# A change to a kernel

A Trainium2 kernel in raw Bass. Each change is traced through the code before it is run; then its result is given, and at the end why.

## The inputs

From the reference program:

~~~python
kernel_name = 'mk_flamingo_gated_d2_seqx_r4_74d05b'
~~~

The reference program's inputs, by name, type and shape:

~~~text
x: float32 [8, 256, 256]
ctx_512: float32 [8, 120, 128]
g_xattn: float32 [2]
g_ffn: float32 [2]
L0_xattn_Wq: float32 [256, 256]
L0_xattn_bq: float32 [256]
L0_xattn_Wk: float32 [128, 256]
L0_xattn_bk: float32 [256]
L0_xattn_Wv: float32 [128, 256]
L0_xattn_bv: float32 [256]
L0_ffn_gate_w: float32 [12, 256]
L0_ffn_expert_bias: float32 [12]
L0_ffn_w1: float32 [8, 512, 256]
L0_ffn_w2: float32 [8, 256, 512]
L1_xattn_Wq: float32 [256, 256]
L1_xattn_bq: float32 [256]
L1_xattn_Wk: float32 [128, 256]
L1_xattn_bk: float32 [256]
L1_xattn_Wv: float32 [128, 256]
L1_xattn_bv: float32 [256]
L1_xattn_Wo: float32 [256, 256]
L1_xattn_bo: float32 [256]
L1_ffn_weight: float32 [256, 256]
L1_ffn_bias: float32 [256]
~~~

## The kernel

This version passes the check below. Parts that the changes do not touch are left out, as marked.

~~~python
import itertools
from contextlib import ExitStack
import concourse.bass as bass
import numpy as np
from concourse import mybir
ALU = mybir.AluOpType
ACT = mybir.ActivationFunctionType
AX = mybir.AxisListType.X
F32, F32R, BF16, F16, I32 = (mybir.dt.float32, mybir.dt.float32r, mybir.dt.bfloat16, mybir.dt.float16,
                             mybir.dt.int32)
P = 128
B, S, D = 8, 256, 256
LK = 120
U = S // P
TILES = B * U
# ... lines 16 to 19 left out
E_ALL, E_FFN, FF = 12, 8, 512
# ... lines 21 to 26 left out
BLOCKS = 2 * TILES + E_FFN - 1
PAIRS = (BLOCKS + 1) // 2
# ... lines 29 to 37 left out
class Chain:
    def __init__(self, eng, sem, tick):
        self.eng, self.sem, self.tick, self.n, self.seen = eng, sem, tick, 0, 0
    def mark(self, ins):
        ins.then_inc(self.sem, 1)
        self.n = self.n + 1
        self.seen += 1
    def settle(self):
        self.eng.wait_ge(self.sem, self.n)
# ... lines 47 to 57 left out
def build(nc, x, ctxT, wq0T, wk0, wv0, bq0, bk0, bv0, gateT, gbias, wmoe, wq1, wk1, wv1, wo1,
          bq1, bk1, bv1, bo1, wfT, bf, gains, c_ident, c_tri, c_count, c_token, c_head, out):
    ctx = ExitStack()
    with ctx:
# ... lines 62 to 67 left out
        bank = [two[i // 2][:, i % 2 * 512:i % 2 * 512 + 512] for i in range(8)]
# ... lines 69 to 82 left out
        slot_i = sb("slot_i", [P, BLOCKS], I32)
        goal_i = sb("goal_i", [P, BLOCKS], I32)
# ... lines 85 to 99 left out
        wf_sb = sb("wf_sb", [P, C * D])
        red = sb("red", [P, 16])
# ... lines 102 to 130 left out
        before = sb("before", [P, E_FFN, E_FFN], F32, con)
# ... lines 132 to 174 left out
        cols_are = sb("cols_are", [P, BLOCKS, 2], F16, rt)
        onerow = sb("onerow", [P, 2, 4, P, 2], F16, rt)
        onecol = sb("onecol", [P, TILES, BLOCKS, 2], F16, rt)
        tokcol = sb("tokcol", [P, TILES, BLOCKS, 2], F16, rt)
        cmp = sb("cmp", [P, BLOCKS + 4, E_FFN - 1], F32, rt)
        blk = sb("blk", [P, BLOCKS + 4], F32, rt)
        blks = sb("blks", [P, 2, PAIRS], F32, rt)
        spare = sb("spare", [P, 2], F32, rt)
        second = sb("second", [P, BLOCKS], F32, rt)
        unused = sb("unused", [P, BLOCKS], F32, rt)
# ... lines 185 to 250 left out
        (ctx_in, gate_in, con_in, wk_in, wq_in, wv_in, id_in, cst_in, wf_in, l1_in) = sems(
            "ctx_in gate_in con_in wk_in wq_in wv_in id_in cst_in wf_in l1_in")
        (set_up, gain_ok, act_tick, dve_tick, pool_tick, dve_own, pool_own) = sems(
            "set_up gain_ok act_tick dve_tick pool_tick dve_own pool_own")
# ... lines 255 to 266 left out
        (pairs_ok, rank_done, dif_ok, ex_ok, onerow_ok, onerow_used, slots_done, slots_kept, blocks_kept, goals_kept, iota_ok, zeroed) = sems(
            "pairs_ok rank_done dif_ok ex_ok onerow_ok onerow_used slots_done slots_kept blocks_kept goals_kept iota_ok "
# ... lines 269 to 279 left out
        (red_ok, red_done, scale_ok, scale2_ok, one2_ok, sxn_ok, wf8_ok, ym_ok, yf_ok, yt_ok, y8_done, y8T_ok, acc_done,
         zf_ok, of_ok) = sems(
            "red_ok red_done scale_ok scale2_ok one2_ok sxn_ok wf8_ok ym_ok yf_ok yt_ok y8_done y8T_ok acc_done zf_ok "
# ... lines 283 to 291 left out
        def live(i, k, n):
            return not isinstance(i, int) or 0 <= 2 * i + k + n < BLOCKS
# ... lines 294 to 353 left out
        def _(sp):
# ... lines 355 to 380 left out
            sp.dma_start(wf_sb[:], wfT).then_inc(wf_in, 16)
# ... lines 382 to 390 left out
            sp.wait_ge(y_done, BLOCKS)
            sp.dma_start(bf_sb[:], bf.partition_broadcast(3)).then_inc(wf_in, 16)
            for k in range(2):
                sp.wait_ge(y_stored[k], 16 * ((BLOCKS + 1 - k) // 2))
            y_b = y_d[1:1 + 2 * TILES * P, :].rearrange("(k b p u) n -> b p k (u n)", k=2, p=P, u=U)
            for u, sem_of in ((0, y_half), (1, y_here[0])):
                sp.dma_start(yg[:, 0, :, u, :], y_b[0][:, :, u * D:(u + 1) * D]).then_inc(sem_of, 16)
            for b in range(1, B):
                wait(sp, x2_ok, 2 * (b - 1))
                sp.dma_start(yg[:, b % 2].rearrange("p k u n -> p k (u n)"), y_b[b]).then_inc(y_here[b % 2], 16)
            out_b = out.rearrange("(b p u) n -> p b (u n)", p=P, u=U)
            for b in range(B):
                sp.wait_ge(of_ok, b + 1)
                sp.dma_start(out_b[:, b:b + 1, :], of[:, b % 4:b % 4 + 1, :]).then_inc(stored[b % 4], 16)
            for k in range(4):
                sp.wait_ge(stored[k], 16 * (B // 4))
        @block.gpsimd
        def _(pool):
            pool.dma_start(ident[:], c_ident).then_inc(id_in, 16)
            pool.dma_start(gains_sb[:], gains.partition_broadcast(P)).then_inc(cst_in, 16)
            pool.dma_start(tri[:], c_tri).then_inc(cst_in, 16)
            pool.dma_start(count[:], c_count).then_inc(cst_in, 16)
            pool.dma_start(token[:], c_token).then_inc(cst_in, 16)
            pool.dma_start(kmask[:], c_head).then_inc(cst_in, 16)
            pool.memset(half[:], -0.5)
            pool.memset(mean0[:], EPS)
            pool.memset(mean1[:], EPS)
            pool.memset(v0[:, :, VP:VP + 1], 1.0)
            pool.memset(gate_sb[:, :, E_ALL:GATES], 0.0)
            pool.memset(unit[:, 0:1], 1.0)
            pool.memset(unit[:, 1:2], -1.0)
            pool.memset(ones[:], 1.0).then_inc(set_up, 1)
            pool.memset(wh[:, E_FFN * WE - ZEROS:].bitcast(F32), 0.0).then_inc(set_up, 1)
            pool.wait_ge(set_up, 1)
            own = Chain(pool, pool_own, pool_tick)
            def root0(k):
                lo, hi = ROOTS0[k]
                pool.wait_ge(var0_ok, hi)
                own.mark(pool.tensor_tensor(rstd0[:, lo:hi, :], var0[:, lo:hi, :], half[:, 0:hi - lo, :], ALU.pow))
                own.settle()
                pool.tensor_tensor(std0[:, lo:hi, :], var0[:, lo:hi, :], rstd0[:, lo:hi, :], ALU.mult).then_inc(rstd0_ok, 1)
            def root1(k):
                lo, hi = ROOTS1[k]
                pool.wait_ge(var1_ok, hi)
                t, n = slice(U * lo, U * hi), U * (hi - lo)
                rstd, less = x3[:, t, D], x3[:, t, D + 1]
                own.mark(pool.tensor_tensor(rstd, var1[:].rearrange("p b u -> p (b u)")[:, t], half[:].rearrange("p b u -> p (b u)")[:, 0:n], ALU.pow))
                own.settle()
                pool.tensor_tensor(less, less1[:].rearrange("p b u -> p (b u)")[:, t], rstd, ALU.mult).then_inc(rstd1_ok, 1)
            def low(n):
                pool.wait_ge(split_h, n + 1)
                c = cols(n, CHUNK)
                pool.tensor_tensor(wl[:, c], wl[:, c].bitcast(F32), wh[:, c], ALU.subtract).then_inc(split_l, 1)
            def lows(lo, hi):
                for n in range(lo, hi):
                    low(n)
            root0(0)
            root0(1)
            lows(0, 4)
            root0(2)
            lows(4, 6)
            root0(3)
            low(6)
            root1(0)
            lows(7, 10)
            root1(1)
            lows(10, 12)
            root1(2)
            lows(12, 14)
            root1(3)
            low(14)
            root1(4)
# ... lines 463 to 470 stand in the diff
            def gather(n):
                wait(pool, xq_ok, n - 1)
                pool.indirect_dma_start(xg[:, n % 2, :], None, xn_d, bass.IndirectOffsetOnAxis(
                    ap=slot_i[:, n:n + 1], axis=0)).then_inc(gathered[n % 2], 16)
            def scatter(n):
                pool.wait_ge(y_kept, n + 1)
                pool.indirect_dma_start(y_d, bass.IndirectOffsetOnAxis(ap=goal_i[:, n:n + 1], axis=0),
                                        y_sb[:, n % 2, :], None).then_inc(y_stored[n % 2], 16)
            for n in range(4):
                gather(n)
            lows(24, 26)
            gather(4)
            low(26)
            gather(5)
            low(27)
            pool.wait_ge(goals_kept, 1)
            pool.wait_ge(zeroed, 16 * ZERO_LOADS)
            for n in range(BLOCKS):
                if n + AHEAD < BLOCKS:
                    gather(n + AHEAD)
                scatter(n)
            def inverse(rstd_t, var_t, less_t, out_sem):
                own.mark(pool.tensor_tensor(rstd_t, var_t, half[:, 0, :], ALU.pow))
                own.settle()
                pool.tensor_tensor(less_t, less_t, rstd_t, ALU.mult).then_inc(out_sem, 1)
            def root2(b):
                pool.wait_ge(var2_ok, b + 1)
                inverse(rstd2[:, b % 2, :], var2[:, b % 2, :], less2[:, b % 2, :], rstd2_ok)
            def root3(b):
                pool.wait_ge(var3_ok, b + 1)
                if b < B - 1:
                    inverse(rstd3[:, b % 2, :], var3[:, b % 2, :], less3[:, b % 2, :], rstd3_ok)
                else:
                    pool.tensor_tensor(rstd3[:, b % 2, :], var3[:, b % 2, :], half[:, 0, :], ALU.pow).then_inc(rstd3_ok, 1)
            def split_keys(b):
                wait(pool, know_ok, b)
                own.mark(pool.tensor_copy(kpart[:, 0].bitcast(F32R), kt1[:, cols(b, C * LK)]))
                own.settle()
                pool.tensor_tensor(kpart[:, 1], kt1[:, cols(b, C * LK)], kpart[:, 0], ALU.subtract).then_inc(kp_ok, 1)
            def values_of(b):
                wait(pool, pv_done2, 4 * (b - 2))
                pool.tensor_copy(vnow[:, b % 3, :, 0:DK],
                                 v1[:, cols(b, D)].rearrange("p (h d) -> p h d", d=DK)).then_inc(v_ok, 1)
            pool.wait_ge(y_done, BLOCKS)
            split_keys(0)
            pool.memset(vnow[:, :, :, DK + 1:2 * DK], 0.0)
            pool.memset(vnow[:, :, :, DK:DK + 1], 1.0)
            values_of(0)
            pool.wait_ge(dve_half, 1)
            pool.tensor_tensor(rstd2[:, 0, 0:1], var2[:, 0, 0:1], half[:, 0, 0:1], ALU.pow).then_inc(pool_half, 1)
            pool.wait_ge(var2_ok, 1)
            own.mark(pool.tensor_tensor(rstd2[:, 0, 1:2], var2[:, 0, 1:2], half[:, 0, 0:1], ALU.pow))
            own.settle()
            pool.tensor_tensor(less2[:, 0, 1:2], less2[:, 0, 1:2], rstd2[:, 0, 1:2], ALU.mult).then_inc(rstd2_ok, 1)
            for t in range(1, B + 4):
                if 0 <= t - 4:
                    root3(t - 4)
                if t < B:
                    split_keys(t)
                    root2(t)
                    values_of(t)
        @block.scalar
        def _(act):
            for dst, src in ((wk0_sb, wk0), (bk0_sb, bk0)):
                act.dma_start(dst[:], src).then_inc(wk_in, 16)
# ... lines 536 to 658 left out
            nc.scalar.activation(cols_are[:], count[:, 0:BLOCKS].unsqueeze(2).to_broadcast([P, BLOCKS, 2]), ACT.Copy,
                                 scale=float(P))
# ... lines 661 to 705 left out
            def slot(i, k):
                if live(i, k, 4):
                    xh_of(*ahead_of(i, k, 4))
                if live(i, k, 5):
                    norm_of(*ahead_of(i, k, 5))
                if live(i, k, 3):
                    th_of(*ahead_of(i, k, 3))
                if live(i, k, 0):
                    keep_y(i, k)
                if live(i, k, 2):
                    gh_of(*ahead_of(i, k, 2))
            def pair(i):
                slot(i, 0)
                slot(i, 1)
# ... lines 720 to 722 left out
            slot(-2, 1)
            for i in range(-1, 1):
                pair(i)
            with act.Fori(1, PAIRS - 3) as i:
                pair(i)
            for i in range(PAIRS - 3, PAIRS):
                pair(i)
# ... lines 730 to 854 left out
            def scaled_up(b):
# ... lines 856 to 858 left out
                nc.scalar.activation(ym[:, b % 4, :], xn_sb[:, cols(b, U * D)], ACT.Abs,
                                     scale=red[:, 12:13]).then_inc(ym_ok, 1)
# ... lines 861 to 864 left out
            def rescale(b):
                act.wait_ge(acc_done, b + 1)
                wait(act, of_ok, b - 1)
                nc.scalar.activation(zf[:, b % 2, :], bank[4 + b % 4][:], ACT.Copy, scale=red[:, 13:14]).then_inc(zf_ok, 1)
# ... lines 869 to 895 left out
        def _(dve):
            own = Chain(dve, dve_own, dve_tick)
            def tile_of(b, u):
                return x_tile(2 * b + u)
            def spreads(b, stat_t, mean_t):
                for u in range(U):
                    ins = dve.bn_stats(stat_t[:, u, :], tile_of(b, u))
                own.mark(ins)
                own.settle()
                for u in range(U):
                    ins = dve.bn_aggr(mean_t[:, b, u, 0:2], stat_t[:, u, :])
                own.mark(ins)
                own.settle()
            def stats0(b):
                x_here(dve, b)
                spreads(b, stat0, mean0)
                dve.tensor_reduce(var0[:, b, :], mean0[:, b, :, 1:3], AX, ALU.add).then_inc(var0_ok, 1)
            def sum_queries():
                dve.wait_ge(wq_in, 32)
                own.mark(dve.tensor_reduce(wsum[:], wq0_sb[:], AX, ALU.add))
                own.settle()
                own.mark(dve.tensor_scalar(wless[:], wsum[:], -1.0 / D, None, ALU.mult))
                own.settle()
# ... lines 919 to 930 left out
            def values_by_gate():
                dve.wait_ge(wvg_done, 1)
                own.mark(dve.tensor_scalar(bvg[:, D:VP], bank[4][:, E_ALL:2 * E_ALL], gain[:, 0:1], None, ALU.mult))
                dve.tensor_scalar(vg[:, D:VP], bank[4][:, 0:E_ALL], gain[:, 0:1], None, ALU.mult).then_inc(vg_ok, 1)
                own.settle()
# ... lines 936 to 946 left out
            def max0_of(b):
# ... lines 948 to 950 left out
                own.mark(dve.tensor_reduce(lowest[:, b % 2, :], at[:, :, 0:LK], AX, ALU.max, negate=True))
                dve.tensor_copy(xgate[:, b], at[:, :, LK:KP])
                own.settle()
# ... lines 954 to 957 left out
            def add_x1(b):
                dve.wait_ge(pv_done, b + 1)
                at = two[1][:].rearrange("p (u n) -> p u n", u=U)
                own.mark(dve.reciprocal(rsum[:], at[:, :, VP]))
                own.settle()
# ... lines 963 to 969 left out
            def stats1(b):
                dve.wait_ge(x1_done, b + 1)
                spreads(b, stat1, mean1)
                dve.tensor_reduce(less1[:, b, :], mean1[:, b, :, 0:1], AX, ALU.max, negate=True)
                dve.tensor_reduce(var1[:, b, :], mean1[:, b, :, 1:3], AX, ALU.add).then_inc(var1_ok, 1)
            dve.wait_ge(set_up, 1)
            def then(ins):
                own.mark(ins)
                own.settle()
# ... lines 979 to 988 left out
            def highest(k, src):
                then(dve.tensor_reduce(top[:, k], src, AX, ALU.max))
            def mark_highest(k, src):
                then(dve.tensor_tensor(marked, src, wide(top[:, k], E_ALL), ALU.is_equal))
                then(dve.scalar_tensor_tensor(marked, marked, -64.0, over(count[:, 0:E_ALL], TILES), ALU.mult, ALU.add))
            def keep_first(k):
                then(dve.tensor_reduce(pick[:], marked, AX, ALU.min))
                then(dve.tensor_tensor(hot[:, k], marked, wide(pick[:], E_ALL), ALU.is_equal))
# ... lines 997 to 1009 left out
            dve.tensor_tensor(before[:], over(count[:, 0:E_FFN], E_FFN), wide(count[:, 0:E_FFN], E_FFN), ALU.is_lt)
# ... lines 1011 to 1023 left out
            max0_of(3)
            copy_v0(3)
            stats1(1)
            add_x1(2)
            max0_of(4)
            copy_v0(4)
            stats1(2)
            add_x1(3)
            max0_of(5)
            copy_v0(5)
            stats1(3)
            add_x1(4)
            max0_of(6)
            copy_v0(6)
            stats1(4)
            add_x1(5)
            max0_of(7)
            copy_v0(7)
            add_x1(6)
            stats1(5)
            add_x1(7)
            stats1(6)
            stats1(7)
            logits_of(0, B - 1)
            logits_of(B - 1, B)
            dve.memset(pairs[:, TILES, :], 0.0)
            highest(0, logits)
            mark_highest(0, logits)
            keep_first(0)
            leave()
            highest(1, logits)
            mark_highest(1, logits)
            keep_first(1)
            dve.tensor_tensor(pairs[:, 0:TILES], hot[:, 0, :, 0:E_FFN], hot[:, 1, :, 0:E_FFN], ALU.add).then_inc(pairs_ok, 1)
            dve.tensor_tensor(dif[:], top[:, 1, :], top[:, 0, :], ALU.subtract).then_inc(dif_ok, 1)
            then(dve.tensor_reduce(valid[:].rearrange("p k t -> p (k t)"),
                                   hot[:].rearrange("p k t e -> p (k t) e")[:, :, 0:E_FFN], AX, ALU.add))
            dve.tensor_scalar(prod[:, :, :, E_FFN], valid[:], -1.0, -float(FAR), ALU.add, ALU.mult)
            dve.wait_ge(rank_done, 1)
            ranks = bank[2][:, 0:P].rearrange("p (t e) -> p t e", e=E_FFN)
            then(dve.tensor_scalar(rows_up[:], bank[2][:, P:P + E_FFN], HALF_BLOCK, BLOCK_UP, ALU.add, ALU.add))
            then(dve.tensor_scalar(rows_up[:], rows_up[:], BLOCK_UP + P, None, ALU.max))
            then(dve.scalar_tensor_tensor(ahead[:], over(rows_up[:], E_FFN), -BLOCK_UP, before[:], ALU.add, ALU.mult))
            then(dve.tensor_reduce(first[:], ahead[:], AX, ALU.add))
            then(dve.tensor_tensor(place[:], over(first[:], TILES), ranks, ALU.add))
            then(dve.tensor_tensor(prod[:, :, :, 0:E_FFN], hot[:, :, :, 0:E_FFN],
                                   place[:].unsqueeze(1).to_broadcast([P, 2, TILES, E_FFN]), ALU.mult))
            then(dve.tensor_reduce(pos[:], prod[:].rearrange("p k t e -> p (k t) e"), AX, ALU.add))
            then(dve.tensor_scalar(up[:], pos[:], -HALF_BLOCK, BLOCK_UP, ALU.add, ALU.add))
            dve.tensor_scalar(col[:].rearrange("p t k -> p (t k)"), up[:], -BLOCK_UP, None, ALU.add)
            then(dve.scalar_tensor_tensor(row[:].rearrange("p t k -> p (t k)"), up[:], -BLOCK_UP, pos[:], ALU.add,
                                          ALU.subtract))
            def by_two(ap, n, m):
                return ap.unsqueeze(2).to_broadcast([P, n, m, 2])
            dve.wait_ge(iota_ok, 1)
            then(dve.tensor_tensor(onecol[:], cols_are[:].unsqueeze(1).to_broadcast([P, TILES, BLOCKS, 2]),
                                   by_two(col[:], TILES, BLOCKS), ALU.is_equal))
            then(dve.tensor_tensor(tokcol[:], onecol[:], by_two(token16[:], TILES, BLOCKS), ALU.mult))
            for n in range(4):
                wait(dve, onerow_used, n - 1)
                dve.tensor_tensor(onerow[:, n % 2], rows_are[:].unsqueeze(1).to_broadcast([P, 4, P, 2]),
                                  by_two(row[:, 4 * n:4 * n + 4], 4, P), ALU.is_equal).then_inc(onerow_ok, 1)
            dve.wait_ge(xn_stored, 16 * B)
            dve.tensor_scalar(spare[:], token[:, 0:2], 2.0 * TILES * P + 1.0, None, ALU.add)
            then(dve.scalar_tensor_tensor(cmp[:], over(first[:, 1:E_FFN], BLOCKS + 4), 1.0 / P,
                                          wide(count[:, 0:BLOCKS + 4], E_FFN - 1), ALU.mult, ALU.is_le))
# ... lines 1090 to 1098 stand in the diff
                                               float(E_FFN ** (k + 1)), blks[:, k - 1, :] if k else blk[:, 0:BLOCKS:2],
                                               ALU.mult, ALU.add)
# ... lines 1101 to 1119 stand in the diff
                    then(dve.tensor_scalar(dif[:], ex[:], 1.0, None, ALU.add))
                    then(dve.reciprocal(wgt[:, 0, :], dif[:]))
                    then(dve.tensor_tensor(wgt[:, 1, :], wgt[:, 0, :], ex[:], ALU.mult))
                    then(dve.tensor_tensor(wval[:], wgt[:], valid[:], ALU.mult))
                elif part == 1:
                    then(dve.tensor_scalar(cw[:], wval[:].rearrange("p k t -> p (k t)"), gain[:, 1:2], 0.5, ALU.mult, ALU.mult))
                    then(dve.tensor_tensor(wgt[:], wgt[:], wval[:], ALU.subtract))
                    then(dve.tensor_tensor(cz[:], wgt[:, 0, :], wgt[:, 1, :], ALU.add))
                    then(dve.tensor_scalar(cz[:], cz[:], gain[:, 1:2], None, ALU.mult))
                else:
                    dve.tensor_tensor(add_x[:], cz[:], x3[:, :, D + 1], ALU.mult)
                    then(dve.tensor_tensor(keep_x[:], cz[:], x3[:, :, D], ALU.mult))
                    then(dve.tensor_scalar(keep_x[:], keep_x[:], 1.0, None, ALU.add))
            def scale_of_wf():
                own.settle()
                then(dve.tensor_scalar(red[:, 3:4], red[:, 3:4], 1e-12, None, ALU.max))
                then(dve.reciprocal(red[:, 5:6], red[:, 3:4]))
                then(dve.tensor_scalar(red[:, 7:8], red[:, 5:6], FP8_MAX, FP8_MAX, ALU.mult, ALU.min))
                then(dve.reciprocal(red[:, 9:10], red[:, 7:8]))
            def xl_of(i, k):
                wait(dve, xh_ok, 2 * i + k + 1)
                dve.tensor_tensor(xl[:, k, :], bank[k][:, 0:D], xh[:, k, :], ALU.subtract).then_inc(xl_ok, 1)
            def gate_of(i, k):
                wait(dve, th_ok, 2 * i + k + 1)
                wait(dve, g_done, 2 * i + k - 1)
                dve.scalar_tensor_tensor(gate[:, k, :], th[:], 1.0, bank[2 + k][:], ALU.add, ALU.mult).then_inc(gate_ok, 1)
            def gl_of(i, k):
                wait(dve, gh_ok, 2 * i + k + 1)
                dve.tensor_tensor(gl[:, k, :], bank[4 + k][:], gh[:, k, :], ALU.subtract).then_inc(gl_ok, 1)
            def slot(i, k):
                if live(i, k, 4):
                    xl_of(*ahead_of(i, k, 4))
                if live(i, k, 3):
                    gate_of(*ahead_of(i, k, 3))
                if live(i, k, 2):
                    gl_of(*ahead_of(i, k, 2))
            def pair(i):
                slot(i, 0)
                slot(i, 1)
            def pair_xz(i):
                for k in range(2):
# ... lines 1161 to 1168 stand in the diff
                    weights(n)
                else:
                    scale_of_wf()
            with dve.Fori(2, B + 2) as i:
                pair_xz(i)
            with dve.Fori(B + 2, PAIRS - 3) as i:
                pair(i)
            for i in range(PAIRS - 3, PAIRS):
                pair(i)
            def combine(b, u):
                t = x_tile(2 * b + u)
                if (b, u) == (0, 0):
                    dve.wait_ge(y_half, 16)
                else:
                    dve.wait_ge(y_here[b % 2], 16 * (b // 2 + 1))
                for k in range(2):
                    ins = dve.scalar_tensor_tensor(t, yg[:, b % 2, k, u, :], cw[:, cols((2 * b + u) + k * TILES, 1)], t,
                                                   ALU.mult, ALU.add)
                    if k == 0:
                        then(ins)
                ins.then_inc(x2_ok, 1)
            def stats2(b, u):
                dve.wait_ge(x2_ok, 2 * b + u + 1)
                dve.bn_stats(stat2[:, u, :], x_tile(2 * b + u)).then_inc(st2_ok, 1)
            def spread(stat_t, mean_t, var_t, less_t, out_sem):
                for u in range(U):
                    ins = dve.bn_aggr(mean_t[:, u, :], stat_t[:, u, :])
                then(ins)
                dve.tensor_scalar(less_t, mean_t[:, :, 0], -1.0, None, ALU.mult)
                dve.tensor_scalar(var_t, mean_t[:, :, 1], EPS, None, ALU.add).then_inc(out_sem, 1)
            def spread2(b):
                dve.wait_ge(st2_ok, 2 * b + 2)
                wait(dve, xn2_ok, b - 1)
                spread(stat2, mean2[:, b % 2], var2[:, b % 2, :], less2[:, b % 2, :], var2_ok)
            def spread_half(u, out_sem):
                dve.wait_ge(st2_ok, u + 1)
                then(dve.bn_aggr(mean2[:, 0, u, :], stat2[:, u, :]))
                dve.tensor_scalar(less2[:, 0, u:u + 1], mean2[:, 0, u, 0:1], -1.0, None, ALU.mult)
                dve.tensor_scalar(var2[:, 0, u:u + 1], mean2[:, 0, u, 1:2], EPS, None, ALU.add).then_inc(out_sem, 1)
            def low_q_half(u, n, q_sem, out_sem):
                dve.wait_ge(q_sem, n)
                for m in range(C):
                    ins = dve.scalar_tensor_tensor(ql[:, 0, m, rows(u)], bank[u][:, m * S + u * P:m * S + u * P + P],
                                                   bq1_sb[:, m:m + 1], qh[:, 0, m, rows(u)], ALU.add, ALU.subtract)
                ins.then_inc(out_sem, 1)
            def low_q(b):
                dve.wait_ge(q_ok, b + 1)
                for m in range(C):
                    ins = dve.scalar_tensor_tensor(ql[:, b % 2, m, :], bank[1][:, m * S:(m + 1) * S], bq1_sb[:, m:m + 1],
                                                   qh[:, b % 2, m, :], ALU.add, ALU.subtract)
                ins.then_inc(ql_ok, 1)
            def maxima(b, u, p):
                dve.wait_ge(s_done, 2 * b + u + 1)
                src = ring(ring_of_scores(b, u) + p)[:].rearrange("p (j n) -> p j n", j=2)[:, :, 0:HG * LK]
                dve.tensor_reduce(nm[:, u, 2 * HG * p:2 * HG * (p + 1)].rearrange("p (j h) -> p j h", j=2),
                                  src.rearrange("p j (h k) -> p j h k", k=LK), AX, ALU.max, negate=True).then_inc(max_ok, 1)
            def split_max(b):
                dve.wait_ge(max_ok, 4 * b + 4)
                wait(dve, nt_done, b)
                at = nmx[:].rearrange("p u (j i) -> p (u j) i", i=2 * DK)
                src = nm[:].rearrange("p u (j i) -> p (u j) i", i=HG)
                then(dve.tensor_copy(at[:, :, 0:2 * HG:2].bitcast(F32R), src))
                dve.tensor_tensor(at[:, :, 1:2 * HG:2], src, at[:, :, 0:2 * HG:2], ALU.subtract).then_inc(nmx_ok, 1)
            def divide(b, r):
                dve.wait_ge(w_done, 2 * b + r + 1)
                wait(dve, ot_done, 2 * (b - 1) + r + 1)
# ... lines 1235 to 1261 left out
            def largest_of(b):
                dve.wait_ge(xn3_ok, b + 1)
                dve.tensor_reduce(amx[:, b:b + 1], xn_sb[:, cols(b, U * D)], AX, ALU.max,
                                  apply_absolute_value=True).then_inc(amax_ok, 1)
            def quantise_wf():
                then(dve.tensor_scalar(wf_sb[:], wf_sb[:], red[:, 7:8], None, ALU.mult))
                then(dve.tensor_scalar(wfm[:], wf_sb[:], 2.0 ** 20, None, ALU.mult))
                then(dve.tensor_scalar(wfe[:], wfm[:].bitcast(I32), EXPONENT, HALF_BIT, ALU.bitwise_and, ALU.bitwise_or))
                then(dve.scalar_tensor_tensor(wf_sb[:], wfe[:].bitcast(F32), LEAST, wf_sb[:], ALU.max, ALU.add))
                dve.scalar_tensor_tensor(wf8[:], wfe[:].bitcast(F32), LEAST, wf_sb[:], ALU.max,
# ... lines 1272 to 1274 left out
            dve.wait_ge(y_done, BLOCKS)
# ... lines 1276 to 1285 left out
            then(dve.tensor_reduce(own_col[:], heads, AX, ALU.add))
            then(dve.tensor_reduce(own_head[:], own_col[:].rearrange("p j i -> p i j"), AX, ALU.add))
# ... lines 1288 to 1292 left out
            def largest_of_last():
                for u in range(U):
                    dve.wait_ge(xc3_last, u + 1)
                    ins = dve.tensor_reduce(rowmax[:, u:u + 1], xn_sb[:, cols(2 * (B - 1) + u, D)], AX, ALU.max,
                                            apply_absolute_value=True)
# ... lines 1298 to 1301 left out
            def split_bf():
                dve.wait_ge(wf_in, 32)
                then(dve.tensor_scalar(bfp[:], bf_sb[:], red[0:3, 7:8], None, ALU.mult))
# ... lines 1305 to 1361 left out
            dve.tensor_reduce(red[:, 0:1], amx[:], AX, ALU.max, apply_absolute_value=True).then_inc(red_ok, 1)
            dve.wait_ge(red_done, 2)
            then(dve.tensor_reduce(red[:, 2:3], bank[0][:, 0:P], AX, ALU.max))
            then(dve.reciprocal(red[:, 4:5], red[:, 2:3]))
            dve.tensor_scalar(red[:, 12:13], red[:, 4:5], FP8_MAX * 2.0 ** 20, FP8_MAX * 2.0 ** 20, ALU.mult,
                              ALU.min).then_inc(scale_ok, 1)
            then(dve.tensor_scalar(red[:, 6:7], red[:, 4:5], FP8_MAX, FP8_MAX, ALU.mult, ALU.min))
# ... lines 1369 to 1371 left out
            def push(b):
                dve.wait_ge(yf_ok, b + 1)
                wait(dve, y8_done, b - 1)
                dve.scalar_tensor_tensor(yt[:, b % 2, :], xn_sb[:, cols(b, U * D)], red[:, 6:7], ym[:, b % 4, :], ALU.mult,
# ... lines 1376 to 1381 left out
            then(dve.tensor_scalar(sxp[:], ones[:], red[0:3, 6:7], None, ALU.mult))
# ... lines 1383 to 1388 left out
            own.mark(dve.reciprocal(red[:, 8:9], red[:, 6:7]))
            push(1)
            own.settle()
            dve.tensor_scalar(red[:, 13:14], red[:, 8:9], red[:, 9:10], None, ALU.mult).then_inc(scale2_ok, 1)
# ... lines 1393 to 1411 left out
        def _(pe):
# ... lines 1413 to 1539 left out
                                        start=True, stop=True)
                    else:
                        ins = pe.matmul(p1_bank(n)[0:LK, 0:D], ctxT_sb[:, m * LK:(m + 1) * LK], wv1_sb[:], start=True,
                                        stop=True)
                    ins.then_inc(p1_mm, 1)
            def busy(dst, n):
                for _ in range(n):
                    pe.matmul(dst, wh[:, 0:P], wh[:, 0:CHUNK], start=True, stop=True, skip_group_check=True)
            warm(1)
            transpose_x0(0)
            transpose_wk()
            warm(1)
            merge()
            merge_biases()
            keys_by_query(0)
            gate_sums()
            keys_by_query(1)
            transpose_wv()
            keys_by_query(2)
            transpose_x0(1)
            values_gate()
            scores0(0)
            keys_by_query(3)
            values0(0)
            scores0(1)
            transpose_prob(0)
            keys_by_query(4)
            transpose_x0(2)
            attend(0)
            values0(1)
            scores0(2)
            transpose_prob(1)
            transpose_x0(3)
            keys_by_query(5)
            attend(1)
            scores0(3)
            values0(2)
            transpose_prob(2)
            transpose_x0(4)
            values0(3)
            attend(2)
            scores0(4)
            transpose_prob(3)
            transpose_x0(5)
            values0(4)
            attend(3)
            scores0(5)
            transpose_prob(4)
            transpose_x0(6)
            values0(5)
            attend(4)
            scores0(6)
            transpose_prob(5)
            transpose_x0(7)
            values0(6)
            attend(5)
            scores0(7)
            transpose_prob(6)
            values0(7)
            attend(6)
            transpose_prob(7)
            attend(7)
            def whole(c, n, b):
                pe.wait_ge(red_ok, n)
                pe.transpose(bank[b][:, 0:P], red[:, c:c + 1].to_broadcast([P, P]), ident[:]).then_inc(red_done, 1)
            products1(0, 3)
# ... lines 1606 to 1612 stand in the diff
            for n in range(1, TILES + 1):
                ins = pe.matmul(bank[2][:, n * E_FFN:W], tri[:, P:2 * P], pm[:, 0:W - n * E_FFN], start=False,
                                stop=n == TILES, skip_group_check=True)
            ins.then_inc(rank_done, 1)
            products1(9, len(P1))
            busy(bank[5], 16)
            for n in range(4):
                pe.wait_ge(onerow_ok, n + 1)
                for m in range(8):
                    ins = pe.matmul(bank[3][:, 0:BLOCKS], onerow[:, n % 2, m // 2, :, m % 2],
                                    tokcol[:, 4 * n + m // 2, :, m % 2], start=(n == m == 0), stop=(n == 3 and m == 7))
                ins.then_inc(onerow_used if n < 3 else slots_done, 1)
                if n < 3:
                    busy(bank[5], 1)
            def experts(i):
                e = pe.value_load(blk_i[0:1, cols(i, 1)], min_val=0, max_val=E_FFN ** 4 - 1)
                return [e // E_FFN ** k % E_FFN * WE for k in range(4)]
# ... lines 1630 to 1638 stand in the diff
                wait(pe, y_kept, 2 * i + k - 1)
            def y_part(k, e, n):
                c, part = n // 3, n % 3
                a = slice(c * P, (c + 1) * P)
                ins = pe.matmul(bank[6 + k][:, 0:D], (gl if part == 2 else gh)[:, k, a],
                                (wl if part == 1 else wh)[:, bass.ds(e + (C * FF + c * D), D)], start=n == 0,
                                stop=n == 3 * FC - 1)
                if n == 3 * FC - 1:
                    ins.then_inc(y_done, 1)
            def wait_h(i, k):
                if isinstance(i, int) and 2 * i + k < E_FFN:
                    pe.wait_ge(split_l, min(PER_EXPERT * (2 * i + k + 1), POOL_LOWS))
                wait(pe, xl_ok, 2 * i + k + 1)
                wait(pe, gate_ok, 2 * i + k - 1)
            def h_part(k, e, n):
                c, part = n // 3, n % 3
                ins = pe.matmul(bank[2 + k][:], (xl if part == 2 else xh)[:, k, c * P:(c + 1) * P],
                                (wl if part == 1 else wh)[:, bass.ds(e + c * FF, FF)], start=n == 0, stop=n == 3 * C - 1)
                if n == 3 * C - 1:
                    ins.then_inc(h_done, 1)
            def wait_x(i, k):
                wait(pe, xq_ok, 2 * i + k + 1)
                wait(pe, xl_ok, 2 * i + k - 1)
            def x_part(k, c):
                ins = pe.transpose(bank[k][:, c * P:(c + 1) * P], xq[:, k, c * P:(c + 1) * P], ident[:])
                if c == C - 1:
                    ins.then_inc(xgT_done, 1)
            def wait_g(i, k):
                wait(pe, gate_ok, 2 * i + k + 1)
                wait(pe, gl_ok, 2 * i + k - 1)
            def g_part(k, c):
                ins = pe.transpose(bank[4 + k][:, c * P:(c + 1) * P], gate[:, k, c * P:(c + 1) * P], ident[:])
                if c == FC - 1:
                    ins.then_inc(g_done, 1)
            def mix(i, k, e_y, e_h):
                y, h, x, g = live(i, k, 0), live(i, k, 3), live(i, k, 4), live(i, k, 2)
                (hi, hk), (xi, xk), (gi, gk) = ahead_of(i, k, 3), ahead_of(i, k, 4), ahead_of(i, k, 2)
                if x:
                    wait_x(xi, xk)
                    for c in range(C):
                        x_part(xk, c)
                if h:
                    wait_h(hi, hk)
                for n in range(3 * C):
                    if h:
                        h_part(hk, e_h, n)
                    if y:
                        if n == 0:
                            wait_y(i, k)
                        y_part(k, e_y, 2 * n)
                        y_part(k, e_y, 2 * n + 1)
                if g:
                    wait_g(gi, gk)
                    for c in range(FC):
                        g_part(gk, c)
            def pair(i):
                e = experts(i)
# ... lines 1696 to 1703 stand in the diff
                pair(i)
            for i in range(PAIRS - 3, PAIRS):
                pair(i)
            def transpose_x(b):
                pe.wait_ge(xn2_ok, b + 1)
                wait(pe, vT_ok, 2 * (b - 1))
                for c in range(C):
                    for u in range(U):
                        ins = pe.transpose(bank[0][:, c * S + u * P:c * S + u * P + P],
                                           xq2[:, b % 2, u, c * P:(c + 1) * P], ident[:])
                ins.then_inc(xt_done, 1)
            def transpose_half(u, n, xn_sem, out_sem):
                pe.wait_ge(xn_sem, n)
                for c in range(C):
                    ins = pe.transpose(bank[u][:, c * S + u * P:c * S + u * P + P], xq2[:, 0, u, c * P:(c + 1) * P], ident[:])
                ins.then_inc(out_sem, 1)
            def queries_half(u, n, xT_sem, out_sem):
                pe.wait_ge(xT_sem, n)
                for m in range(C):
                    for c in range(C):
                        ins = pe.matmul(bank[u][:, m * S + u * P:m * S + u * P + P], wq1_sb[:, c, m * P:(m + 1) * P],
                                        xT2[:, c, rows(u)], start=(c == 0), stop=(c == C - 1))
                ins.then_inc(out_sem, 1)
            def unread(n, width, at=2):
                for _ in range(n):
                    pe.matmul(bank[at][:, 0:width], wq1_sb[:, 0, 0:P], wq1_sb[:].rearrange("p c n -> p (c n)")[:, 0:width],
                              start=True, stop=True)
            def transpose_max(b):
                pe.wait_ge(nmx_ok, b + 1)
                wait(pe, oT_ok, min(b, B - 2))
                for u in range(U):
                    ins = pe.transpose(bank[0][:, u * P:(u + 1) * P], nmx[:, u, :], ident[:])
                ins.then_inc(nt_done, 1)
            def queries(b, m):
                pe.wait_ge(xt_ok, b + 1)
                wait(pe, o_ok, 2 * (b - 1))
                for c in range(C):
                    ins = pe.matmul(bank[1][:, m * S:(m + 1) * S], wq1_sb[:, c, m * P:(m + 1) * P], xT2[:, c, :],
                                    start=(c == 0), stop=(c == C - 1))
                if m == C - 1:
                    ins.then_inc(q_done, 1)
            def scores(b, u):
                if (b, u) == (0, 0):
                    pe.wait_ge(dve_half, 2)
                else:
                    pe.wait_ge(ql_ok, b + 1)
                pe.wait_ge(know_ok, b + 1)
                n = ring_of_scores(b, u)
                ring_free(pe, n)
                ring_free(pe, n + 1)
                for c in range(C):
                    for i, (q, part) in enumerate(((qh, 0), (qh, 1), (ql, 0))):
                        for j in range(NB):
                            g = slice(32 * j, 32 * j + 32)
                            at = j % 2 * 512 + c * 2 * LK
                            ins = pe.matmul(ring(n + j // 2)[:, at:at + 2 * LK], q[g, b % 2, c, u * P:(u + 1) * P],
                                            know[g, b % 2, part * C + c].rearrange("p k n -> p (k n)"),
                                            start=(i == 0), stop=(i == 2), skip_group_check=True)
                ins.then_inc(s_done, 1)
            def products_by_key(b, r, k, i, tiles):
                for j in range(2 * tiles.start, 2 * tiles.stop):
                    g = slice(32 * j, 32 * j + 32)
                    at = j % 2 * 512 + k * S
                    w, a = ((know[g, b % 2, r, k, :], qh[g, b % 2, r, :]),
                            (know[g, b % 2, C + r, k, :], qh[g, b % 2, r, :]),
                            (know[g, b % 2, r, k, :], ql[g, b % 2, r, :]),
# ... lines 1770 to 1840 left out
            pe.wait_ge(y_kept, BLOCKS)
# ... lines 1842 to 1926 left out
            whole(0, 2, 0)
# ... lines 1928 to 2011 left out
~~~

## The check

Each version is built for the chip and then run in the instruction-level simulator with its race detector on. The run must end, and the outputs must be finite and agree with the reference within bounds. A version can fail by a data race, a semaphore race, a deadlock, NaN or inf, wrong values, a read of memory that it has not written, or a refusal by the build. The simulator fills memory that was never written with NaN and refuses most reads of bytes that still belong to an earlier tile.

## Change 1, to the kernel above

~~~diff
--- before.py
+++ after.py
@@ -463,8 +463,8 @@
             lows(15, 18)
             root1(5)
             low(18)
+            low(19)
             root1(6)
-            low(19)
             root1(7)
             lows(20, 24)
             pool.wait_ge(slots_kept, 1)
@@ -1090,9 +1090,6 @@
             dve.wait_ge(slots_done, 1)
             dve.tensor_reduce(slot_i[:], bank[3][:, 0:BLOCKS].unsqueeze(2), AX, ALU.max,
                               apply_absolute_value=True).then_inc(slots_kept, 1)
-            dve.tensor_scalar(second[:], bank[3][:, 0:BLOCKS], 0.0, float(TILES * P), ALU.is_lt, ALU.mult)
-            for k in range(2):
-                dve.tensor_scalar(unused[:, k::2], bank[3][:, k:BLOCKS:2], 0.0, spare[:, k:k + 1], ALU.is_equal, ALU.mult)
             then(dve.tensor_reduce(blk[:], cmp[:], AX, ALU.add))
             for k, n in enumerate((1, 3, 4)):
                 ins = dve.scalar_tensor_tensor(blk_i[:] if k == 2 else blks[:, k, :], blk[:, n:n + BLOCKS:2],
@@ -1101,19 +1098,16 @@
                 if k < 2:
                     then(ins)
             ins.then_inc(blocks_kept, 1)
-            then(dve.tensor_tensor(second[:], second[:], unused[:], ALU.add))
-            dve.wait_ge(slots_kept, 1)
-            dve.tensor_tensor(goal_i[:], slot_i[:], second[:], ALU.add).then_inc(goals_kept, 1)
-            dve.wait_ge(wf_in, 16)
-            dve.tensor_reduce(red[:, 1:2], wf_sb[:], AX, ALU.max, apply_absolute_value=True).then_inc(red_ok, 1)
+            dve.tensor_scalar(second[:], bank[3][:, 0:BLOCKS], 0.0, float(TILES * P), ALU.is_lt, ALU.mult)
+            for k in range(2):
+                ins = dve.tensor_scalar(unused[:, k::2], bank[3][:, k:BLOCKS:2], 0.0, spare[:, k:k + 1], ALU.is_equal, ALU.mult)
+            own.mark(ins)
             def low(n):
                 dve.wait_ge(split_h, n + 1)
                 c = cols(n, CHUNK)
                 own.mark(dve.tensor_tensor(wl[:, c], wl[:, c].bitcast(F32), wh[:, c], ALU.subtract))
             for n in range(POOL_LOWS, CHUNKS):
                 low(n)
-            dve.wait_ge(red_done, 1)
-            own.mark(dve.tensor_reduce(red[:, 3:4], bank[4][:, 0:P], AX, ALU.max))
             def weights(part):
                 if part == 0:
                     dve.wait_ge(ex_ok, 1)
@@ -1161,8 +1155,19 @@
                     slot(i, k)
                     t = 2 * i + (k - 4)
                     dve.tensor_scalar(x_tile(t), x_tile(t), keep_x[:, cols(t, 1)], add_x[:, cols(t, 1)], ALU.mult, ALU.add)
-            pair(-2)
-            pair(-1)
+            xl_of(0, 0)
+            xl_of(0, 1)
+            own.settle()
+            then(dve.tensor_tensor(second[:], second[:], unused[:], ALU.add))
+            dve.wait_ge(slots_kept, 1)
+            dve.tensor_tensor(goal_i[:], slot_i[:], second[:], ALU.add).then_inc(goals_kept, 1)
+            dve.wait_ge(wf_in, 16)
+            dve.tensor_reduce(red[:, 1:2], wf_sb[:], AX, ALU.max, apply_absolute_value=True).then_inc(red_ok, 1)
+            gate_of(0, 0)
+            slot(-1, 0)
+            dve.wait_ge(red_done, 1)
+            own.mark(dve.tensor_reduce(red[:, 3:4], bank[7][:, 0:P], AX, ALU.max))
+            slot(-1, 1)
             for n, (i, k) in enumerate(((0, 0), (0, 1), (1, 0), (1, 1))):
                 slot(i, k)
                 if n < 3:
@@ -1606,7 +1611,7 @@
             pe.wait_ge(x1_done, B)
             busy(bank[3], 2)
             products1(3, 9)
-            busy(bank[3], 8)
+            busy(bank[3], 13)
             pe.wait_ge(pairs_ok, 1)
             pm, W = pairs[:].rearrange("p t e -> p (t e)"), P + E_FFN
             pe.matmul(bank[2][:, 0:W], tri[:, 0:P], pm, start=True, stop=False, skip_group_check=True)
@@ -1630,9 +1635,7 @@
             busy(bank[5], 8)
             pe.wait_ge(blocks_kept, 1)
             e0, e1 = experts(0), experts(1)
-            busy(bank[5], 4)
-            whole(1, 1, 4)
-            busy(bank[5], 4)
+            busy(bank[5], 5)
             pe.wait_ge(p1_act, len(P1))
             def wait_y(i, k):
                 wait(pe, gl_ok, 2 * i + k + 1)
@@ -1696,8 +1699,10 @@
                 for k in range(2):
                     mix(i, k, e[k], e[2 + k])
             mix(-2, 0, None, None)
-            for s, e in ((-3, e0[0]), (-2, e0[1]), (-1, e1[0])):
-                mix(s // 2, s % 2, None, e)
+            mix(-2, 1, None, e0[0])
+            mix(-1, 0, None, e0[1])
+            whole(1, 1, 7)
+            mix(-1, 1, None, e1[0])
             for i in range(3):
                 pair(i)
             with pe.Fori(3, PAIRS - 3) as i:
~~~

### Trace

1. Hunks in order.
 - Pool: `low(19)` moves ahead of `root1(6)` (`split_h`, `split_l`, `wl`, `rstd1_ok`).
 - DVE: the `second` and `unused` reads of bank 3 move from before the `blk` reduction to after `blocks_kept`; the last one gets `own.mark(ins)`.
 - DVE: the `goal_i` add, the `red[:, 1:2]` reduction and the `red[:, 3:4]` reduction leave this place; the last now reads bank 7 instead of bank 4.
 - DVE: `pair(-2)`, `pair(-1)` become explicit calls with the moved work between them.
 - PE: `busy(bank[3], 8)` becomes 13.
 - PE: `whole(1, 1, 4)` and two `busy(bank[5], 4)` become `busy(bank[5], 5)`.
 - PE: the `mix` loop is unrolled, with `whole(1, 1, 7)` between `mix(-1, 0)` and `mix(-1, 1)`.

2. Pool. `low(19)` waits `split_h` >= 20 and increments `split_l`. The sequence of lows is still 18, 19, 20, so each `split_l` count stands for the same chunks. Could it now block `root1(6)` for ever? That needs ACT to issue its twentieth split behind a wait, direct or through other engines, on the `rstd1_ok` that `root1(6)` gives. The ACT lines that order splits and norms are left out. Nothing printed shows such a wait, so this stays a residual risk only.

3. DVE bank 3 reads. `slots_done` is waited on first, then `slot_i` is reduced, `blk` and `blk_i` are built, and `blocks_kept` rises before `second` and `unused` read `bank[3][:, 0:BLOCKS]`. Can PE overwrite bank 3 meanwhile? After `blocks_kept`, PE runs `busy(bank[5], 5)`, waits for `p1_act`, and `mix(-2, 0)` transposes block 0 into bank 0. `mix(-2, 1)` writes bank 1 (block 1's transpose) and bank 2 (block 0's h). Bank 3 is first written by h of block 1 in `mix(-1, 0)`, after `wait(pe, xl_ok, 2 * i + k + 1)`, that is `xl_ok` >= 2. The second `xl_ok` comes from `xl_of(0, 1)`, issued on DVE after the bank 3 reads. The Trainium skill states that the VectorE queue is strict FIFO and that the next op normally follows the pipeline flush. That it is not a data-visibility fence concerns a dependent read of fresh writes; here the earlier instructions only read PSUM, and `xl_of(0, 1)` itself waits for ACT work on a PE transpose issued later. ACT's `th_of` of block 1 reads bank 3 only after that h. Closed by `xl_ok` >= 2.

4. `second` and `unused` as operands. `spare` is written before the `cmp` instruction, whose `then` settles. Then `second` and both `unused` slices (k = 0: 20 columns, k = 1: 19 of 39) are written, and the last is marked. The lows 28..31, if CHUNKS is 32, add marks. Before `second + unused`, `own.settle()` waits the full `own.n`, which covers the marked `unused` and, by FIFO, the two before it. `slot_i` is covered by `dve.wait_ge(slots_kept, 1)`. The add is itself followed by a settle through `then`, so `goal_i` reads settled bytes.

5. DVE sequence of slots. Old: `slot(-2, 0)` has only offset 4 live (-4+4 = 0), giving `xl_of(0, 0)`. `slot(-2, 1)` gives `xl_of(0, 1)` (offset 4 = 1) and `gate_of(0, 0)` (offset 3 = 0). New: those three calls, same order, then `slot(-1, 0)` (xl 2, gate 1, gl 0) and `slot(-1, 1)` (xl 3, gate 2, gl 1). All semaphore counts agree.

6. PE sequence. Old s = -3, -2, -1 are `mix(-2, 1)` with `e0[0]`, `mix(-1, 0)` with `e0[1]`, `mix(-1, 1)` with `e1[0]`. The new calls are the same.

7. Can the moved waits form a cycle?
 - DVE `xl_of(0, 0)` and `xl_of(0, 1)` need `xh_ok` 2, hence block 1's transpose. In `mix(-2, 1)` that stands before `wait_h`, so it does not wait for DVE.
 - The gathers feeding it need `slots_kept`, which is given earlier; `gather(2)` to `gather(5)` need `xq_ok` 1 to 4. Pool reaches `pool.wait_ge(goals_kept, 1)` after `gather(5)`; DVE gives it after `xl_of(0, 1)`, which needs only blocks 0 and 1.
 - DVE then gives `red_ok` 1 after `wf_in` 16, which SP's first `wf_sb` load supplies; the second `wf_in` load stands behind `y_done`.
 - `gate_of(0, 0)` needs `th_ok` 1, from h of block 0 in `mix(-2, 1)`, which needs `xl_ok` 1.
 - `slot(-1, 0)` needs `xh_ok` 3, `th_ok` 2, `gh_ok` 1, all from `mix(-1, 0)`: x of block 2 (`xl_ok` >= 1), h of block 1 (`xl_ok` >= 2), g of block 0 (`gate_ok` >= 1). Every one precedes `whole` on PE.
 - DVE then waits `red_done` 1. PE's `whole(1, 1, 7)` waits `red_ok` 1, already given, and does not need `slot(-1, 0)` to finish.
 - `mix(-1, 1)` needs `xq_ok` 4, `xl_ok` 3, `gate_ok` 2 and `gate_ok` >= 1; block 1's gate and block 2's xl come in `slot(-1, 0)`, before the `red_done` wait.
 No cycle among these.

8. Bank 7. Before `whole`: PE has waited `p1_act` for all products, and `xl_ok` 2, which follows from ACT's `xh_of` and DVE's own stream, so earlier readers on those queues precede it. During: DVE reads `bank[7][:, 0:P]` after `red_done`, which is attached to the transpose itself. After: the first y into bank 7 is block 1, in `mix(0, 1)`, behind `wait_y` with `gl_ok` >= 2. `gl_of(0, 1)` gives that count and stands in `slot(-1, 1)`, after the bank 7 reduction on DVE. Block 0's y goes to bank 6. Block 1's y has `start=n == 0`, so the transpose's written bits and data do not enter its sum. Using bank 4 at this point would have met g of block 0; bank 7 does not.

9. The `red` columns. `red[:, 1:2]` is written before `red_ok`; `whole` reads column 1. `red[:, 3:4]` is marked and `scale_of_wf` opens with `own.settle()`, after the three `weights` calls, whose `then` also settles. The next `red_ok` increment is much later, so the wait for 1 has one source.

10. Expert lows on DVE (28..31) still precede `xl_of(0, 0)`, so PE's h, behind `xl_ok`, still finds them. `wl` in DVE's part does not move.

11. `busy(bank[3], 13)` sits where 8 stood, in the same bank with `start=True, stop=True`, before the slots matmul opens bank 3 with `start=(n == m == 0)`. The fewer `busy(bank[5])` calls carry no semaphore. Only timing changes.

12. New operands: `bank[7][:, 0:P]` is a 128-column fp32 PSUM region within one bank, legal for the transpose's output and for a DVE read, with the same form as bank 4. No new buffers are added.

13. Weighing. The riskiest new access is the bank 7 round trip, closed by `gl_ok` >= 2 before y of block 1; next are the late bank 3 reads, closed by `xl_ok` >= 2. What remains is the unseen ACT split order against `low(19)`, which could only show as a deadlock. The forecast is that the version passes.

Verdict before the run: it passes the check (chance of passing: 84 in 100).

### Result

The version passed the check. It also gave the right result on a Trainium2 chip.

## Why change 1 passed

A near version failed with a data race:

~~~text
RaceCondition: Single-core race (core 0)
READ(second) without proper synchronization with prior op WRITE(second) which is DVE instruction #224, but this READ is only synchronized with DVE instructions through #223.
Prior Instruction I-1871 : DVE TensorScalarPtr out=[dt.float32@second_set:[[39, 128], [1, 39]]] in=[dt.float32@two1_set+512:[[1024, 128], [1, 39]], 0, 2048] op0=AluOpType.is_lt reverse0=False op1=AluOpType.mult reverse1=False apply_transpose=False is_tensor_scalar_addr=False is_scalar_tensor_tensor=False is_tensor_tensor_scan=False negate_second_output=False 
[cut]
~~~

From that version to this one:

~~~diff
--- before.py
+++ after.py
@@ -1101,5 +1101,6 @@
             dve.tensor_scalar(second[:], bank[3][:, 0:BLOCKS], 0.0, float(TILES * P), ALU.is_lt, ALU.mult)
             for k in range(2):
-                dve.tensor_scalar(unused[:, k::2], bank[3][:, k:BLOCKS:2], 0.0, spare[:, k:k + 1], ALU.is_equal, ALU.mult)
+                ins = dve.tensor_scalar(unused[:, k::2], bank[3][:, k:BLOCKS:2], 0.0, spare[:, k:k + 1], ALU.is_equal, ALU.mult)
+            own.mark(ins)
             def low(n):
                 dve.wait_ge(split_h, n + 1)
@@ -1157,4 +1158,5 @@
             xl_of(0, 0)
             xl_of(0, 1)
+            own.settle()
             then(dve.tensor_tensor(second[:], second[:], unused[:], ALU.add))
             dve.wait_ge(slots_kept, 1)
~~~

The riskiest move is the `second`/`unused` work. In the earlier kernel both were written before `then(dve.tensor_reduce(blk[:], cmp[:], AX, ALU.add))`, whose mark and settle came after them on DVE and so covered them. Now they are written after the `blk` chain, and no later `then` stands between them and their sum. Two lines replace that cover: `own.mark(ins)` on the second `unused` write, and `own.settle()` before `then(dve.tensor_tensor(second[:], second[:], unused[:], ALU.add))`.

The near version lacked both. Its run reports the READ of `second` unordered with the WRITE that is DVE instruction #224, synchronised only through #223; the prior instruction printed is the `is_lt`/`mult` over 39 columns of `two1_set+512`, i.e. `bank[3]`. The reader that fits is the sum: the only other printed read of `second`, in the `goal_i` add, comes after the settle of `then`. #223 is likely the `blk_i` op, known through `blocks_kept`, PE, ACT and `xh_ok`. The lows' marks had no settle.

The rule comes from the message and from the Trainium skill's VectorE page: the DRAIN does not make a same-engine read-after-write safe; a semaphore does. The other moves hold by `xl_ok` >= 2 (`bank[3]`), `gl_ok` >= 2 (`bank[7]`) and `gate_ok`/`xl_ok` counts met before the `red_done` wait.

The trace in hindsight. The forecast was right. Step 4 decided it: `own.settle()` "waits the full `own.n`", covering the marked `unused` write and the two writes before it; the near version's race shows that this is the deciding pair of lines. Step 13 ranked the `bank[7]` and `bank[3]` accesses as the risks and left out this same-engine read. The recount agrees: BLOCKS is 39, split 20 and 19; h of block 1 needs `xl_ok` 2; y of block 1 needs `gl_ok` 2, given in `slot(-1, 1)`. Step 2's open doubt about ACT's split order rested on left-out lines, and the pass settles it for the simulator. Step 8's view of earlier `bank[7]` users partly rested on left-out product lines, and step 10's 28..31 on an unprinted CHUNKS.

To carry over. When DVE writes move past the last mark-and-settle that covered them, check that a new mark follows the last write and a settle precedes the first same-engine read.
